# A change to a kernel

A Trainium2 kernel in raw Bass. Each change is traced through the code before it is run; then its result is given, and at the end why.

## The inputs

From the reference program:

~~~python
kernel_name = 'mk_seq_preln_d1_jaxref_r4_9ed6d1'
_drawn_inputs = setup_inputs
def setup_inputs(seed: int=0):
    np.random.seed(seed)
    _w = jnp.asarray
    def _L0_attn_setup():
        import jax, jax.numpy as jnp
        import numpy as np
        DIM = 256
        HEADS = 16
        DIM_HEAD = 64
        DIM_INNER = HEADS * DIM_HEAD
        def rms_norm(x, gamma):
            eps = 1e-12
            norm = jnp.maximum(jnp.linalg.norm(x, axis=-1, keepdims=True), eps)
            return x / norm * x.shape[-1] ** 0.5 * (gamma + 1.0)
        key = jax.random.key(seed)
        k1, k2, k3 = jax.random.split(key, 3)
        x = jax.random.normal(k1, (2, 512, DIM), dtype=jnp.float32)
        gamma = jnp.zeros((DIM,), dtype=jnp.float32)
        w_qkv = jax.random.normal(k2, (DIM, DIM_INNER * 3), dtype=jnp.float32) * DIM ** (-0.5)
        w_out = jax.random.normal(k3, (DIM_INNER, DIM), dtype=jnp.float32) * DIM_INNER ** (-0.5)
        return {'x': x, 'gamma': gamma, 'w_qkv': w_qkv, 'w_out': w_out}
    _L0_attn_in = _L0_attn_setup()
    def _L0_ffn_setup():
        import jax, jax.numpy as jnp
        import numpy as np
        NUM_EXPERTS = 8
        TOP_K = 2
        key = jax.random.key(seed)
        ks = jax.random.split(key, 4)
        B, S, H, F = (4, 1024, 256, 1024)
        x = jax.random.normal(ks[0], (B, S, H), dtype=jnp.float32)
        router_w = jax.random.normal(ks[1], (H, NUM_EXPERTS), dtype=jnp.float32) * 0.02
        w1 = jax.random.normal(ks[2], (H, F), dtype=jnp.float32) * 0.02
        b1 = jnp.zeros((F,), dtype=jnp.float32)
        w2 = jax.random.normal(ks[3], (F, H), dtype=jnp.float32) * 0.02
        b2 = jnp.zeros((H,), dtype=jnp.float32)
        return {'x': x, 'router_w': router_w, 'w1': w1, 'b1': b1, 'w2': w2, 'b2': b2}
    _L0_ffn_in = _L0_ffn_setup()
    _d = {'L0_attn_x': _L0_attn_in['x'], 'L0_attn_gamma': _L0_attn_in['gamma'], 'L0_attn_w_qkv': _L0_attn_in['w_qkv'], 'L0_attn_w_out': _L0_attn_in['w_out'], 'L0_ffn_router_w': _L0_ffn_in['router_w'], 'L0_ffn_w1': _L0_ffn_in['w1'], 'L0_ffn_b1': _L0_ffn_in['b1'], 'L0_ffn_w2': _L0_ffn_in['w2'], 'L0_ffn_b2': _L0_ffn_in['b2']}
    _x0 = _d['L0_attn_x']
    _d['L0_attn_x'] = jax.random.normal(jax.random.fold_in(jax.random.key(seed), 1), (8, 512, 256), dtype=_x0.dtype)
    del _x0
    return _d
def setup_inputs(seed=0):
    import zlib
    import numpy as np
    out = dict(_drawn_inputs(seed))
    spreads = {'L0_attn_gamma': (0.0, 0.416), 'L0_ffn_b1': (0.0, 0.1), 'L0_ffn_b2': (0.0, 0.1)}
    factors = {'L0_ffn_router_w': 8.0}
    for name, (base, spread) in spreads.items():
        noise = np.random.default_rng([zlib.crc32(name.encode()), seed]).standard_normal(out[name].shape)
        drawn = base * np.exp(spread * noise) if base else spread * noise
        out[name] = jnp.asarray(drawn.astype(out[name].dtype))
    for name, factor in factors.items():
        out[name] = (out[name] * factor).astype(out[name].dtype)
    return out
~~~

## The kernel

This version passes the check below. Parts that the changes do not touch are left out, as marked.

~~~python
from contextlib import ExitStack
import concourse.bass as bass
from concourse import mybir
F32 = mybir.dt.float32
F32R = mybir.dt.float32r
ALU = mybir.AluOpType
ACT = mybir.ActivationFunctionType
AX = mybir.AxisListType
P = 128
B, SEQ, D = 8, 512, 256
HEADS, DH = 16, 64
INNER = HEADS * DH
FF = 1024
EXPERTS = 8
TT = SEQ // P
KT = D // P
FT = FF // P
PAIRS = HEADS // 2
NPAIR = B * PAIRS
NHEAD = B * HEADS
NUNIT = 2 * NHEAD
SPB = 2 * HEADS
LN_EPS = 1e-5
RMS_EPS = 1e-12
SCALE = DH ** -0.5
FIRST_SLOT = -15
LAST_SLOT = NUNIT + 3
FFN_LN_SLOT = NUNIT - 5
PS_SCORE = (0, 2)
PS_PT = 4
PS_OUT = 6
PS_AUX = 7
PS_UP = (0, 1)
PS_XT = 2
PS_ROUTER = 4
PS_LAST_OUT = 7
PS_DOWN = (5, 6)
def plan_aux():
    plan, n_blocks, index = {}, 0, {}
    for slot in range(FIRST_SLOT, LAST_SLOT + 1):
        rel = slot % SPB
        b = slot // SPB
        task = None
        if rel % 4 == 3 and 0 <= (slot + 5) // 4 < NPAIR:
            task = ("q", (slot + 5) // 4)
        elif rel % 4 == 0 and 0 <= (slot + 4) // 4 < NPAIR:
            task = ("k", (slot + 4) // 4)
        elif rel % 8 == 5 and 1 <= (slot + 3) // 8 < NPAIR // 2:
            task = ("v", (slot + 3) // 8, 0)
        elif rel % 8 == 6 and 1 <= (slot + 2) // 8 < NPAIR // 2:
            task = ("v", (slot + 2) // 8, 1)
        elif slot in (1, 2):
            task = ("v", 0, slot - 1)
        elif rel in (25, 26) and 0 <= b + 1 < B:
            task = ("xt", b + 1, rel - 25)
        elif rel in (1, 2) and 0 < b <= B:
            task = ("out", 2 * (b - 1), rel - 1)
        elif rel in (9, 10) and 0 < b < B:
            task = ("out", 2 * (b - 1) + 1, rel - 9)
        if task:
            plan[slot] = (n_blocks, *task)
            index[task] = n_blocks
            n_blocks += 1
    last = [(n_blocks + part, "out", 2 * B - 1, part) for part in range(2)]
    index.update({(kind, *args): n for n, kind, *args in last})
    return plan, index, last
def layer_kernel(nc, x, gamma_cols, w_qkv, w_out, router_w, w1, b1_cols, w2, b2_rows, ident, out):
    aux_at, aux_index, last_out = plan_aux()
    x_v = x.rearrange("b (p t) d -> b p t d", t=TT)
    out_v = out.rearrange("b (p t) d -> b p t d", t=TT)
    x1_dram = nc.dram_tensor("x1_scratch", (B, P, TT, D), F32, kind="Internal").ap()
# ... lines 72 to 76 left out
    with ExitStack() as ctx:
        def sb(name, shape, dt, scope=ctx):
            return scope.enter_context(nc.sbuf_tensor(name, shape, dt))
        def sem(name):
            return ctx.enter_context(nc.semaphore(name))
        ps = ctx.enter_context(nc.psum_tensor("ps", [P, 8, 512], F32))
# ... lines 83 to 87 left out
        gain = sb("gain", [P, KT], F32)
        gamma_sb = sb("gamma_sb", [P, KT], F32)
        b1_sb = sb("b1_sb", [P, FT], F32)
        rw_sb = sb("rw_sb", [P, KT, EXPERTS], F32)
        rw_parts = sb("rw_parts", [P, KT, 2 * EXPERTS], F32R)
# ... lines 93 to 99 left out
        ln_norm = sb("ln_norm", [P, 3, TT], F32)
        ln_scale = sb("ln_scale", [P, TT], F32)
        wstage = sb("wstage", [P, 1024], F32)
        xbuf = sb("xbuf", [P, 2, TT, D], F32)
        xn = sb("xn", [P, TT, D], F32)
        xT = [sb("xT_hi", [P, KT, SEQ], F32R), sb("xT_lo", [P, KT, SEQ], F32R)]
        QL, QH, KH, KL = range(4)
        nat = sb("nat", [P, 4, SEQ], F32R)
        NPROB = 3
        prob = sb("prob", [P, NPROB, 1024], F32)
        pT = [sb("pT_hi", [P, 2, TT, SEQ], F32R), sb("pT_lo", [P, 2, TT, SEQ], F32R)]
        att = ctx.enter_context(ExitStack())
        NSTACK = 3
        stack = sb("stack", [P, NSTACK, 3, SEQ], F32R, att)
        vbuf = sb("vbuf", [P, 2, TT, 4, 2 * DH], F32R, att)
        wout = [sb("wout_hi", [P, PAIRS, D], F32R, att), sb("wout_lo", [P, PAIRS, D], F32R, att)]
        vlo_part = sb("vlo_part", [DH, SEQ], F32, att)
        att32 = sb("att32", [P, SEQ], F32, att)
        NATT = 7
        attT = [sb("attT_hi", [P, NATT, SEQ], F32R, att), sb("attT_lo", [P, NATT, SEQ], F32R, att)]
        negmax = sb("negmax", [P, 4, 2], F32, att)
        rowsum = sb("rowsum", [P, 4, 2], F32, att)
        rowinv = sb("rowinv", [P, 4, 2], F32, att)
        att.close()
        f_x1 = [xbuf[:, 0], prob[:, 0, :].rearrange("p (t d) -> p t d", t=TT), xbuf[:, 1]]
        f_x2 = xn
        f_xT = [(xT[0], nat[:, 0:2]), (xT[1], nat[:, 2:4])]
        f_h = [prob[:, 1, 0:SEQ], prob[:, 1, SEQ:2 * SEQ], prob[:, 2, 0:SEQ]]
# ... lines 128 to 146 left out
        ffn.close()
        s_const = sem("const_loaded")
        s_b2 = sem("b2_loaded")
        s_x = [sem(f"x_loaded{i}") for i in range(2)]
        s_wload = [sem(f"weights_loaded{i}") for i in range(3)]
        s_wstage = sem("ffn_weights_loaded")
        s_whi = sem("weights_hi")
        s_wlo = sem("weights_lo")
        s_half = sem("exponents_set")
        s_dve = sem("dve_step")
        s_var = sem("variance_ready")
        s_pow = sem("powers_ready")
        s_xn = sem("xn_ready")
# ... lines 160 to 174 left out
        s_aux = sem("aux_block_done")
        s_stack = [sem(f"head_stacked{i}") for i in range(NSTACK)]
        s_x1 = sem("x1_stored")
# ... lines 178 to 194 left out
        s_fo = sem("ffn_out_ready")
        s_out = [sem(f"out_stored{i}") for i in range(2)]
        block = ctx.enter_context(nc.Block())
        N_CONST = 5
        N_QKV_CHUNKS = 6
        N_CHUNKS = 12
        def weight_chunk(i):
            if i < 6:
                cols, k = i // 2, i % 2
                c = slice(cols * INNER, (cols + 1) * INNER)
                return wqkv_v[:, k, c], [w[:, k, c] for w in wqkv]
            if i < 8:
                c = slice((i - 6) * 4, (i - 6) * 4 + 4)
                return wout_v[:, c, :], [w[:, c, :].rearrange("p k n -> p (k n)") for w in wout]
            if i < 10:
                return w1_v[:, i - 8, :], [w[:, i - 8, :] for w in w1s]
            c = slice((i - 10) * 4, (i - 10) * 4 + 4)
            return w2_v[:, c, :], [w[:, c, :].rearrange("p k n -> p (k n)") for w in w2s]
        def weight_stage(i):
            return prob[:, i % NPROB, :] if i < N_QKV_CHUNKS else wstage[:, :]
        def wait_weight_loaded(eng, i):
            if i < N_QKV_CHUNKS:
                eng.wait_ge(s_wload[i % NPROB], 16 * (i // NPROB + 1))
            else:
                eng.wait_ge(s_wstage, 16 * (i - N_QKV_CHUNKS + 1))
        def weight_slots(slot):
            first = {-11: [0, 1], -8: [2, 3], 0: [4, 5], 10: [6], 14: [7]}
            if NUNIT - 6 <= slot < NUNIT - 2:
                return [8 + slot - (NUNIT - 6)]
            return first.get(slot, [])
        def ln_task(slot):
            if slot >= FFN_LN_SLOT:
                return (B, slot - FFN_LN_SLOT) if slot - FFN_LN_SLOT < 6 else None
            b, step = divmod(slot - 17, SPB)
            return (b + 1, step) if step < 7 and 0 <= b + 1 < B else None
        def stack_loads_before(slot_of_stack, head):
            return 48 * (head // NSTACK + 1)
        @block.sync
        def _(sp):
            sp.dma_start(xbuf[:, 0], x_v[0]).then_inc(s_x[0], 16)
            for i in range(NPROB):
                sp.dma_start(weight_stage(i), weight_chunk(i)[0]).then_inc(s_wload[i], 16)
            sp.dma_start(identity[:, :], ident).then_inc(s_const, 16)
            sp.dma_start(gamma_sb[:, :], gamma_cols).then_inc(s_const, 16)
            sp.dma_start(b1_sb[:, :], b1_cols).then_inc(s_const, 16)
            for k in range(KT):
                sp.dma_start(rw_sb[:, k, :], rw_v[:, k, :]).then_inc(s_const, 16)
            for i in range(NPROB, N_QKV_CHUNKS):
                sp.wait_ge(s_wlo, i - NPROB + 1)
                sp.dma_start(weight_stage(i), weight_chunk(i)[0]).then_inc(s_wload[i % NPROB], 16)
            for slot in range(FIRST_SLOT, LAST_SLOT + 1):
                b, rel = divmod(slot, SPB)
                if rel == 11 and 0 <= b - 1 < B:
                    sp.wait_ge(s_aux, aux_index[("out", 2 * (b - 1) + 1, 1)] + 1)
                    sp.dma_start(x1_dram[b - 1], xbuf[:, (b - 1) % 2]).then_inc(s_x1, 16)
                if rel == 12 and 1 <= b + 1 < B:
                    if b >= 1:
                        sp.wait_ge(s_x1, 16 * b)
                    sp.dma_start(xbuf[:, (b + 1) % 2], x_v[b + 1]).then_inc(s_x[(b + 1) % 2], 16)
                pair = (slot + 3) // 4
                if rel % 4 == 1 and 0 <= pair < NPAIR:
                    sp.wait_ge(s_aux, aux_index[("k", pair)] + 1)
                    for odd in range(2):
                        head = 2 * pair + odd
# ... lines 259 to 261 left out
                        if head >= NSTACK:
                            sp.wait_ge(s_score, 2 * (head - NSTACK) + 2)
                        sp.dma_start(dst[0:DH, 0:3, :], src[:, QH:KL + 1, :]).then_inc(s_stack[i], 16)
                        sp.dma_start(dst[DH:P, 0:1, :], src[:, QL:QL + 1, :]).then_inc(s_stack[i], 16)
                        sp.dma_start(dst[DH:P, 1:3, :], src[:, KH:KL + 1, :]).then_inc(s_stack[i], 16)
                if slot == FFN_LN_SLOT:
                    sp.wait_ge(s_x1, 16 * (B - 1))
                    sp.dma_start(f_x1[0], x1_dram[0]).then_inc(s_fx1[0], 16)
                for i in weight_slots(slot):
                    if i >= N_QKV_CHUNKS:
                        if i > N_QKV_CHUNKS:
                            sp.wait_ge(s_wlo, i)
                        sp.dma_start(weight_stage(i), weight_chunk(i)[0]).then_inc(s_wstage, 16)
            def load_x1(c):
                sp.dma_start(f_x1[c % 3], x1_dram[c]).then_inc(s_fx1[c % 3], 16)
            def store_out(c, part):
                sp.wait_ge(s_fo, 2 * c + part + 1)
                sp.dma_start(out_v[c][:, 2 * part:2 * part + 2], f_o[:, c % 2, 2 * part:2 * part + 2])\
                    .then_inc(s_out[c % 2], 16)
            sp.wait_ge(s_pt, NUNIT)
            load_x1(1)
            sp.wait_ge(s_score, NUNIT)
            sp.dma_start(b2_sb[:, :], b2_rows).then_inc(s_b2, 16)
            sp.wait_ge(s_aux, aux_index[("out", 2 * B - 1, 1)] + 1)
            sp.dma_start(x1_dram[B - 1], xbuf[:, (B - 1) % 2]).then_inc(s_x1, 16)
            sp.wait_ge(s_x1, 16 * B)
            load_x1(2)
            for c in range(B):
# ... lines 290 to 296 left out
        def _(pe):
            def products(dst, stationary, moving, first, last):
                terms = [(0, 0), (1, 0), (0, 1)]
                for n, (i, j) in enumerate(terms):
                    ins = pe.matmul(dst, stationary[i], moving[j], start=first and n == 0,
                                    stop=last and n == len(terms) - 1)
                return ins
            def scores(n):
                head, half = divmod(n, 2)
                i = head % NSTACK
                if half == 0:
                    pe.wait_ge(s_stack[i], stack_loads_before(i, head))
                if n >= 2:
                    pe.wait_ge(s_exp, n - 1)
                for j in range(2):
                    q0 = (2 * half + j) * P
                    dst = ps[:, PS_SCORE[n % 2] + j, :]
                    pe.matmul(dst, stack[:, i, 0, q0:q0 + P], stack[:, i, 1, :], start=True, stop=False)
                    ins = pe.matmul(dst, stack[:, i, 0, q0:q0 + P], stack[:, i, 2, :], start=False, stop=True)
                ins.then_inc(s_score, 1)
            def transpose_prob(n):
                pe.wait_ge(s_prob, n + 1)
                if n >= 1:
                    pe.wait_ge(s_ptlo, n)
                for j in range(2):
                    for k in range(TT):
                        ins = pe.transpose(ps[:, PS_PT + j, k * P:(k + 1) * P],
                                           prob[:, n % NPROB, j * SEQ + k * P:j * SEQ + (k + 1) * P],
                                           identity[:, :])
                ins.then_inc(s_pt, 1)
            def weighted_values(head, part):
                quad = head // 4
                if part == 0:
                    pe.wait_ge(s_ptlo, 2 * head + 2)
                    pe.wait_ge(s_aux, aux_index[("v", quad, 1)] + 1)
                    if head >= 1:
                        pe.wait_ge(s_head, head)
                for k in range(TT):
                    ins = pe.matmul(ps[:, PS_OUT, :], vbuf[:, quad % 2, k, head % 4, :],
                                    pT[part][:, head % 2, k, :], start=part == 0 and k == 0,
                                    stop=part == 1 and k == TT - 1)
                if part == 1:
                    ins.then_inc(s_pv, 1)
            def aux(block_no, kind, *args):
                if block_no >= 1:
                    pe.wait_ge(s_aux, block_no)
                bank = ps[:, PS_AUX, :]
                if kind == "xt":
                    b, k = args
                    pe.wait_ge(s_xn, b + 1)
                    if b == 0:
                        pe.wait_ge(s_const, 16 * N_CONST)
                    for t in range(TT):
                        ins = pe.transpose(bank[:, t * P:(t + 1) * P], xn[:, t, k * P:(k + 1) * P],
                                           identity[:, :])
                elif kind in "qk":
                    pair, = args
                    base = (kind == "k") * INNER + pair % PAIRS * P
                    pe.wait_ge(s_wlo, 2 if kind == "q" else 4)
                    for k in range(KT):
                        ins = products(bank, [w[:, k, base:base + P] for w in wqkv],
                                       [v[:, k, :] for v in xT], k == 0, k == KT - 1)
                elif kind == "v":
                    quad, part = args
                    base = 2 * INNER + quad % (PAIRS // 2) * 4 * DH
                    pe.wait_ge(s_wlo, 6)
                    for t in range(2):
                        c = (2 * part + t) * P
                        for k in range(KT):
                            ins = products(bank[:, t * D:(t + 1) * D], [v[:, k, c:c + P] for v in xT],
                                           [w[:, k, base:base + 4 * DH] for w in wqkv], k == 0, k == KT - 1)
                elif kind == "out":
                    half, part = args
                    pe.wait_ge(s_wlo, 8)
                    pe.wait_ge(s_att, 4 * half + 4)
                    for t in range(2):
                        c = (2 * part + t) * P
                        for j in range(4):
                            pair = 4 * half + j
                            ins = products(bank[:, t * D:(t + 1) * D],
                                           [a[:, pair % NATT, c:c + P] for a in attT],
                                           [w[:, pair % PAIRS, :] for w in wout], j == 0, j == 3)
                ins.then_inc(s_auxfull, 1)
            def transpose_x2(c):
                pe.wait_ge(s_fx2, c + 1)
                if c == 0:
                    pe.wait_ge(s_exp, NUNIT)
                else:
                    pe.wait_ge(s_fxtlo, c)
                for k in range(KT):
                    for t in range(TT):
                        ins = pe.transpose(ps[:, PS_XT + k, t * P:(t + 1) * P],
                                           f_x2[:, t, k * P:(k + 1) * P], identity[:, :])
                ins.then_inc(s_fxt, 1)
            def route(c):
                pe.wait_ge(s_fxtlo, c + 1)
                if c >= 1:
                    pe.wait_ge(s_frs, c)
                for k in range(KT):
                    for part in range(2):
                        ins = pe.matmul(ps[0:2 * EXPERTS, PS_ROUTER, :], rw_parts[:, k, :],
                                        f_xT[part][c % 2][:, k, :], start=k == 0 and part == 0,
                                        stop=k == KT - 1 and part == 1)
                ins.then_inc(s_frm, 1)
# ... lines 401 to 406 left out
            def up(c, f):
                n = c * FT + f
                if n >= 2:
                    pe.wait_ge(s_gelu, n - 1)
                for k in range(KT):
                    ins = products(ps[:, PS_UP[n % 2], :], [w[:, k, f * P:(f + 1) * P] for w in w1s],
                                   [v[c % 2][:, k, :] for v in f_xT], k == 0, k == KT - 1)
                ins.then_inc(s_up, 1)
            def down(c, tile):
                part, t = divmod(tile, 2)
                if c >= 1 and t == 0:
# ... lines 418 to 426 left out
            for slot in range(FIRST_SLOT, LAST_SLOT + 1):
                if 0 <= slot < NUNIT:
                    scores(slot)
                if slot in aux_at:
                    aux(*aux_at[slot])
                if 0 <= slot - 2 < NUNIT:
                    transpose_prob(slot - 2)
                if slot == NUNIT + 1:
                    transpose_x2(0)
                if 0 <= (slot - 4) // 2 < NHEAD:
                    weighted_values(*divmod(slot - 4, 2))
            route(0)
            pe.wait_ge(s_wlo, N_CHUNKS)
            for c in range(B):
                for f in range(FT):
                    up(c, f)
# ... lines 443 to 458 left out
        def _(act):
            def aux_hi(block_no, kind, *args):
                act.wait_ge(s_auxfull, block_no + 1)
                bank = ps[:, PS_AUX, :]
                if kind == "xt":
                    ins = act.activation(xT[0][:, args[1], :], bank, ACT.Copy, scale=gain[:, args[1]:args[1] + 1])
                elif kind == "q":
                    pair, = args
                    for head in (2 * pair - 2, 2 * pair - 1):
                        if head >= 0:
                            act.wait_ge(s_stack[head % NSTACK], stack_loads_before(head % NSTACK, head))
                    ins = act.activation(nat[:, QH, :], bank, ACT.Copy, scale=SCALE)
                elif kind == "k":
                    ins = act.activation(nat[:, KH, :], bank, ACT.Copy)
                elif kind == "v":
                    quad, part = args
                    ins = act.activation(vbuf[:, quad % 2, 2 * part:2 * part + 2, :, 0:DH],
                                         bank.rearrange("p (t h d) -> p t h d", t=2, h=4), ACT.Copy)
                ins.then_inc(s_auxhi, 1)
            def x2_hi(c):
                act.wait_ge(s_fxt, c + 1)
                act.activation(f_xT[0][c % 2][:, :, :], ps[:, PS_XT:PS_XT + 2, :], ACT.Copy).then_inc(s_fxthi, 1)
            for slot in range(FIRST_SLOT, LAST_SLOT + 1):
                if slot == NUNIT + 2:
                    x2_hi(0)
                for i in weight_slots(slot):
                    wait_weight_loaded(act, i)
                    act.activation(weight_chunk(i)[1][0], weight_stage(i), ACT.Copy).then_inc(s_whi, 1)
                if slot in aux_at and aux_at[slot][1] != "out":
                    aux_hi(*aux_at[slot])
                n = slot - 2
                if 0 <= n < NUNIT:
                    head, half = divmod(n, 2)
# ... lines 492 to 497 left out
                if part == 1 and 0 <= head < NHEAD:
                    act.wait_ge(s_pv, head + 1)
                    act.activation(vlo_part[:, :], ps[DH:P, PS_OUT, :], ACT.Copy).then_inc(s_vlo, 1)
                n = slot
                if 0 <= n < NUNIT:
                    act.wait_ge(s_max, n + 1)
                    if n >= NPROB:
                        act.wait_ge(s_pt, n - NPROB + 1)
                    for j in range(2):
                        ins = act.activation(prob[:, n % NPROB, j * SEQ:(j + 1) * SEQ],
# ... lines 508 to 510 left out
            def copy_logits(c):
                act.wait_ge(s_frm, c + 1)
                act.activation(r_logitT[:, :], ps[0:2 * EXPERTS, PS_ROUTER, :], ACT.Copy).then_inc(s_flt, 1)
            def router_exp(c):
                act.wait_ge(s_frs, c + 1)
                act.activation(r_exp[:, :, :], r_shift[:, :, :], ACT.Exp).then_inc(s_fre, 1)
# ... lines 517 to 532 left out
        def _(pool):
            pool.memset(half_pos[:, :], 0.5).then_inc(s_half, 1)
            pool.memset(half_neg[:, :], -0.5).then_inc(s_half, 1)
            pool.wait_ge(s_half, 2)
            def powers(n):
                pool.wait_ge(s_var, n + 1)
                pool.tensor_tensor(ln_std[:, :], ln_mv[:, :, 1], half_pos[:, :], ALU.pow)
                pool.tensor_tensor(ln_rstd[:, :], ln_veps[:, :], half_neg[:, :], ALU.pow).then_inc(s_pow, 1)
            def times(dst, src, scalar):
                return pool.tensor_scalar(dst, src, scalar, 1.0, ALU.mult, ALU.mult)
            for slot in range(FIRST_SLOT, LAST_SLOT + 2):
                n = slot - 1
                if 0 <= n < NUNIT:
                    pool.wait_ge(s_inv, n + 1)
                    for j in range(2):
                        p = prob[:, n % NPROB, j * SEQ:(j + 1) * SEQ]
                        ins = times(p, p, rowinv[:, n % 4, j:j + 1])
                    ins.then_inc(s_prob, 1)
                task = ln_task(slot)
                if task and task[1] == 4:
                    powers(task[0])
                pair, r = divmod(slot - 8, 4)
                if r == 0 and 0 <= pair < NPAIR:
                    pool.wait_ge(s_head, 2 * pair + 2)
                    if pair >= NATT:
                        pool.wait_ge(s_aux, aux_index[("out", (pair - NATT) // 4, 1)] + 1)
                    pool.tensor_scalar(attT[0][:, pair % NATT, :], att32[:, :], 1.0, 1.0, ALU.mult, ALU.mult)\
                        .then_inc(s_atthi, 1)
                    pool.wait_ge(s_atthi, pair + 1)
                    pool.tensor_tensor(attT[1][:, pair % NATT, :], att32[:, :], attT[0][:, pair % NATT, :],
                                       ALU.subtract).then_inc(s_att, 1)
            for c in range(B):
                for f in range(FT):
                    n = c * FT + f
                    pool.wait_ge(s_gelu, n + 1)
                    if c >= 1 and f == 0:
                        pool.wait_ge(s_down, 2 * c)
                    pool.tensor_scalar(f_hT[0][:, f, :], f_h[n % 3], 1.0, 1.0, ALU.mult, ALU.mult)\
                        .then_inc(s_hhi, 1)
                    if c == 0 and f == 4:
                        powers(B + 1)
                if c + 2 < B:
                    powers(B + c + 2)
        @block.vector
        def _(dve):
            chain = [0]
            def link(ins):
                chain[0] += 1
                ins.then_inc(s_dve, 1)
                dve.wait_ge(s_dve, chain[0])
            def statistics_step(src, t, last):
                link(dve.bn_stats(ln_stats[:, t, :], src))
                link(dve.bn_aggr(ln_mv[:, t, :], ln_stats[:, t, :]))
                if last:
                    dve.tensor_scalar(ln_veps[:, :], ln_mv[:, :, 1], LN_EPS, None, ALU.add).then_inc(s_var, 1)
            def attention_scale():
                root = float(D) ** 0.5
# ... lines 590 to 593 left out
                link(dve.scalar_tensor_tensor(ln_scale[:, :], ln_rstd[:, :], root, ln_norm[:, 2, :],
                                              ALU.mult, ALU.mult))
            def normalise(dst, src, t, scale):
                return dve.tensor_scalar(dst, src, ln_mv[:, t, 0:1], scale[:, t:t + 1], ALU.subtract, ALU.mult)
            def lo(dst, full, hi, scale=None):
                if scale is None:
                    return dve.tensor_tensor(dst, full, hi, ALU.subtract)
                return dve.scalar_tensor_tensor(dst, full, scale, hi, ALU.mult, ALU.subtract)
            def aux_done(block_no, kind, *args):
                bank = ps[:, PS_AUX, :]
                if kind == "out":
                    half, part = args
                    dve.wait_ge(s_auxfull, block_no + 1)
                    if half % 2 == 1:
                        dve.wait_ge(s_aux, aux_index[("out", half - 1, 1)] + 1)
                    dst = xbuf[:, half // 2 % 2, 2 * part:2 * part + 2, :].rearrange("p t d -> p (t d)")
                    dve.tensor_tensor(dst, bank, dst, ALU.add).then_inc(s_aux, 1)
                    return
                hi_no = sum(1 for k in range(block_no + 1) if aux_kind[k] != "out")
                dve.wait_ge(s_auxhi, hi_no)
                if kind == "xt":
                    k = args[1]
                    ins = lo(xT[1][:, k, :], bank, xT[0][:, k, :], gain[:, k:k + 1])
                elif kind == "q":
                    ins = lo(nat[:, QL, :], bank, nat[:, QH, :], SCALE)
                elif kind == "k":
                    ins = lo(nat[:, KL, :], bank, nat[:, KH, :])
                else:
                    quad, part = args
                    v = vbuf[:, quad % 2, 2 * part:2 * part + 2, :, :]
                    ins = lo(v[:, :, :, DH:2 * DH], bank.rearrange("p (t h d) -> p t h d", t=2, h=4),
                             v[:, :, :, 0:DH])
                ins.then_inc(s_aux, 1)
            aux_kind = [t[1] for t in sorted(aux_at.values())] + ["out"] * len(last_out)
            def ffn_stats(c, t):
                if t == 0:
                    dve.wait_ge(s_fx1[c % 3], 16 * (c // 3 + 1))
                statistics_step(f_x1[c % 3][:, t, :], t, t == TT - 1)
# ... lines 632 to 638 left out
            def ffn_split(c):
                dve.wait_ge(s_fxthi, c + 1)
                lo(f_xT[1][c % 2][:, :, :], ps[:, PS_XT:PS_XT + 2, :], f_xT[0][c % 2][:, :, :]).then_inc(s_fxtlo, 1)
            for slot in range(FIRST_SLOT, LAST_SLOT + 1):
                n = slot
                if 0 <= n < NUNIT:
                    dve.wait_ge(s_score, n + 1)
                    dve.tensor_reduce(negmax[:, n % 4, :], ps[:, PS_SCORE[n % 2]:PS_SCORE[n % 2] + 2, :],
                                      AX.X, ALU.max, negate=True).then_inc(s_max, 1)
                n = slot - 1
                if 0 <= n < NUNIT:
                    dve.wait_ge(s_exp, n + 1)
                    dve.reciprocal(rowinv[:, n % 4, :], rowsum[:, n % 4, :]).then_inc(s_inv, 1)
                if slot in aux_at:
                    aux_done(*aux_at[slot])
                n = slot - 2
                if 0 <= n < NUNIT:
                    head, half = divmod(n, 2)
# ... lines 657 to 664 left out
                if part == 1 and 0 <= head < NHEAD:
                    dve.wait_ge(s_vlo, head + 1)
                    if head >= 2 and head % 2 == 0:
                        dve.wait_ge(s_att, head // 2)
                    dve.tensor_tensor(att32[head % 2 * DH:(head % 2 + 1) * DH, :], ps[0:DH, PS_OUT, :],
                                      vlo_part[:, :], ALU.add).then_inc(s_head, 1)
                for i in weight_slots(slot):
                    if i == 0:
                        dve.wait_ge(s_const, 16 * N_CONST)
                        dve.tensor_scalar(gain[:, :], gamma_sb[:, :], 1.0, None, ALU.add)
                        link(dve.tensor_copy(rw_parts[:, :, 0:EXPERTS], rw_sb[:, :, :]))
                        link(lo(rw_parts[:, :, EXPERTS:], rw_sb[:, :, :], rw_parts[:, :, 0:EXPERTS]))
                    dve.wait_ge(s_whi, i + 1)
                    hi_part, lo_part = weight_chunk(i)[1]
                    lo(lo_part, weight_stage(i), hi_part).then_inc(s_wlo, 1)
                task = ln_task(slot)
                if task:
                    b, step = task
                    xb = xbuf[:, b % 2]
                    if step == 0 and b == B:
                        dve.wait_ge(s_fx1[0], 16)
                    elif step == 0:
                        dve.wait_ge(s_x[b % 2], 16 * (b // 2 + 1))
                    if step < 4:
                        statistics_step(xb[:, step, :], step, step == 3)
                    elif step == 5 and b == B:
# ... lines 691 to 694 left out
                    elif step == 6:
                        for t in range(TT):
                            ins = normalise(xn[:, t, :], xb[:, t, :], t, ln_scale)
                        ins.then_inc(s_xn, 1)
            def routing_shift(c):
                dve.wait_ge(s_frt, c + 1)
# ... lines 701 to 763 left out
def kernel(**inputs):
# ... lines 765 to 767 left out
    get = lambda name: np.asarray(inputs[name])
# ... lines 769 to 782 left out
    args = [nc.dram_tensor(k, v.shape, mybir.dt.from_np(v.dtype), kind="ExternalInput").ap()
            for k, v in arrays.items()]
    out = nc.dram_tensor("out_y", (B, SEQ, D), F32, kind="ExternalOutput").ap()
# ... lines 786 to 789 left out
~~~

## The check

Each version is built for the chip and then run in the instruction-level simulator with its race detector on. The run must end, and the outputs must be finite and agree with the reference within bounds. A version can fail by a data race, a semaphore race, a deadlock, NaN or inf, wrong values, a read of memory that it has not written, or a refusal by the build. The simulator fills memory that was never written with NaN and refuses most reads of bytes that still belong to an earlier tile. The race detector takes semaphore waits and drains, with what follows from them, as order. Queue order serves between TensorE's matmuls and transposes, except in the row-tile case below; on another engine it does not order a compute instruction's write after an earlier compute instruction's read, whatever the distance. It also counts as data races, when nothing orders them, two engines on one PSUM bank and 32-partition quadrant, reads included; two matmuls from different row tiles of one tiling mode into one bank and quadrant; and two Pool instructions in which different Q7 cores both read or both write the same 16 partitions, the cores being counted from each operand's start partition. A wait on an engine's compute instruction covers its earlier compute instructions. Most reads of SBUF or PSUM bytes last written under another tensor's name are refused, padding included.

## Change 1, to the kernel above

~~~diff
--- before.py
+++ after.py
@@ -36,34 +36,31 @@
 PS_LAST_OUT = 7
 PS_DOWN = (5, 6)
 def plan_aux():
-    plan, n_blocks, index = {}, 0, {}
+    plan, index = {}, {}
+    def add(slot, *task):
+        index[task] = len(index)
+        plan.setdefault(slot, []).append((index[task], *task))
     for slot in range(FIRST_SLOT, LAST_SLOT + 1):
-        rel = slot % SPB
-        b = slot // SPB
-        task = None
+        b, rel = divmod(slot, SPB)
         if rel % 4 == 3 and 0 <= (slot + 5) // 4 < NPAIR:
-            task = ("q", (slot + 5) // 4)
-        elif rel % 4 == 0 and 0 <= (slot + 4) // 4 < NPAIR:
-            task = ("k", (slot + 4) // 4)
-        elif rel % 8 == 5 and 1 <= (slot + 3) // 8 < NPAIR // 2:
-            task = ("v", (slot + 3) // 8, 0)
-        elif rel % 8 == 6 and 1 <= (slot + 2) // 8 < NPAIR // 2:
-            task = ("v", (slot + 2) // 8, 1)
-        elif slot in (1, 2):
-            task = ("v", 0, slot - 1)
-        elif rel in (25, 26) and 0 <= b + 1 < B:
-            task = ("xt", b + 1, rel - 25)
-        elif rel in (1, 2) and 0 < b <= B:
-            task = ("out", 2 * (b - 1), rel - 1)
-        elif rel in (9, 10) and 0 < b < B:
-            task = ("out", 2 * (b - 1) + 1, rel - 9)
-        if task:
-            plan[slot] = (n_blocks, *task)
-            index[task] = n_blocks
-            n_blocks += 1
-    last = [(n_blocks + part, "out", 2 * B - 1, part) for part in range(2)]
-    index.update({(kind, *args): n for n, kind, *args in last})
-    return plan, index, last
+            add(slot, "q", (slot + 5) // 4)
+        if rel % 4 == 0 and 0 <= (slot + 4) // 4 < NPAIR:
+            add(slot, "k", (slot + 4) // 4)
+        if rel % 8 in (5, 6) and 1 <= (slot + 3) // 8 < NPAIR // 2:
+            add(slot, "v", (slot + 3) // 8, rel % 8 - 5)
+        if slot in (1, 2):
+            add(slot, "v", 0, slot - 1)
+        if rel in (25, 26) and b + 1 < B:
+            add(slot, "xt", b + 1, rel - 25)
+        if rel in (25, 26) and 0 <= b:
+            add(slot, "out", 2 * b, rel - 25)
+        if rel in (1, 2) and 0 < b:
+            add(slot, "out", 2 * b - 2, rel + 1)
+        if rel in (9, 10, 17, 18) and 0 < b < B:
+            add(slot, "out", 2 * b - 1, (9, 10, 17, 18).index(rel))
+    for tile in range(TT):
+        add(LAST_SLOT + 1, "out", 2 * B - 1, tile)
+    return plan, index, plan.pop(LAST_SLOT + 1)
 def layer_kernel(nc, x, gamma_cols, w_qkv, w_out, router_w, w1, b1_cols, w2, b2_rows, ident, out):
     aux_at, aux_index, last_out = plan_aux()
     x_v = x.rearrange("b (p t) d -> b p t d", t=TT)
@@ -100,7 +97,8 @@
         ln_norm = sb("ln_norm", [P, 3, TT], F32)
         ln_scale = sb("ln_scale", [P, TT], F32)
         wstage = sb("wstage", [P, 1024], F32)
-        xbuf = sb("xbuf", [P, 2, TT, D], F32)
+        xin = sb("xin", [P, TT, D], F32)
+        xres = sb("xres", [P, TT, D], F32)
         xn = sb("xn", [P, TT, D], F32)
         xT = [sb("xT_hi", [P, KT, SEQ], F32R), sb("xT_lo", [P, KT, SEQ], F32R)]
         QL, QH, KH, KL = range(4)
@@ -121,7 +119,7 @@
         rowsum = sb("rowsum", [P, 4, 2], F32, att)
         rowinv = sb("rowinv", [P, 4, 2], F32, att)
         att.close()
-        f_x1 = [xbuf[:, 0], prob[:, 0, :].rearrange("p (t d) -> p t d", t=TT), xbuf[:, 1]]
+        f_x1 = [xin[:, :, :], prob[:, 0, :].rearrange("p (t d) -> p t d", t=TT), xres[:, :, :]]
         f_x2 = xn
         f_xT = [(xT[0], nat[:, 0:2]), (xT[1], nat[:, 2:4])]
         f_h = [prob[:, 1, 0:SEQ], prob[:, 1, SEQ:2 * SEQ], prob[:, 2, 0:SEQ]]
@@ -147,11 +145,12 @@
         ffn.close()
         s_const = sem("const_loaded")
         s_b2 = sem("b2_loaded")
-        s_x = [sem(f"x_loaded{i}") for i in range(2)]
-        s_wload = [sem(f"weights_loaded{i}") for i in range(3)]
-        s_wstage = sem("ffn_weights_loaded")
+        s_x = sem("x_loaded")
+        s_xres = sem("residual_loaded")
+        s_wload = [sem(f"weights_loaded{i}") for i in range(4)]
         s_whi = sem("weights_hi")
         s_wlo = sem("weights_lo")
+        s_wlo_pool = sem("weights_lo_pool")
         s_half = sem("exponents_set")
         s_dve = sem("dve_step")
         s_var = sem("variance_ready")
@@ -195,8 +194,10 @@
         s_fo = sem("ffn_out_ready")
         s_out = [sem(f"out_stored{i}") for i in range(2)]
         block = ctx.enter_context(nc.Block())
+        EARLY_BANKS = (7, 6, 4, 5, 7)
+        def aux_bank(block_no):
+            return EARLY_BANKS[block_no] if block_no < len(EARLY_BANKS) else PS_AUX
         N_CONST = 5
-        N_QKV_CHUNKS = 6
         N_CHUNKS = 12
         def weight_chunk(i):
             if i < 6:
@@ -210,18 +211,26 @@
                 return w1_v[:, i - 8, :], [w[:, i - 8, :] for w in w1s]
             c = slice((i - 10) * 4, (i - 10) * 4 + 4)
             return w2_v[:, c, :], [w[:, c, :].rearrange("p k n -> p (k n)") for w in w2s]
+        stage_of = [0, 1, 2, 3, 0, 1] + [3] * (N_CHUNKS - 6)
+        nth_in_stage = [stage_of[:i].count(stage_of[i]) for i in range(N_CHUNKS)]
+        POOL_CHUNKS = (2, 3)
+        slot_of_chunks = {-8: [0, 1, 2, 3], -3: [4, 5], 12: [6], 18: [7]}
+        slot_of_chunks.update({NUNIT - 6 + i: [8 + i] for i in range(4)})
         def weight_stage(i):
-            return prob[:, i % NPROB, :] if i < N_QKV_CHUNKS else wstage[:, :]
+            return prob[:, stage_of[i], :] if stage_of[i] < NPROB else wstage[:, :]
         def wait_weight_loaded(eng, i):
-            if i < N_QKV_CHUNKS:
-                eng.wait_ge(s_wload[i % NPROB], 16 * (i // NPROB + 1))
+            eng.wait_ge(s_wload[stage_of[i]], 16 * (nth_in_stage[i] + 1))
+        def wait_weight_split(eng, i):
+            if i in POOL_CHUNKS:
+                eng.wait_ge(s_wlo_pool, i - POOL_CHUNKS[0] + 1)
             else:
-                eng.wait_ge(s_wstage, 16 * (i - N_QKV_CHUNKS + 1))
+                eng.wait_ge(s_wlo, i + 1 - sum(j < i for j in POOL_CHUNKS))
+        def load_weight(sp, i):
+            if nth_in_stage[i]:
+                wait_weight_split(sp, max(j for j in range(i) if stage_of[j] == stage_of[i]))
+            sp.dma_start(weight_stage(i), weight_chunk(i)[0]).then_inc(s_wload[stage_of[i]], 16)
         def weight_slots(slot):
-            first = {-11: [0, 1], -8: [2, 3], 0: [4, 5], 10: [6], 14: [7]}
-            if NUNIT - 6 <= slot < NUNIT - 2:
-                return [8 + slot - (NUNIT - 6)]
-            return first.get(slot, [])
+            return slot_of_chunks.get(slot, [])
         def ln_task(slot):
             if slot >= FFN_LN_SLOT:
                 return (B, slot - FFN_LN_SLOT) if slot - FFN_LN_SLOT < 6 else None
@@ -231,26 +240,30 @@
             return 48 * (head // NSTACK + 1)
         @block.sync
         def _(sp):
-            sp.dma_start(xbuf[:, 0], x_v[0]).then_inc(s_x[0], 16)
-            for i in range(NPROB):
-                sp.dma_start(weight_stage(i), weight_chunk(i)[0]).then_inc(s_wload[i], 16)
+            sp.dma_start(xin[:, :, :], x_v[0]).then_inc(s_x, 16)
+            load_weight(sp, 0)
+            load_weight(sp, 1)
             sp.dma_start(identity[:, :], ident).then_inc(s_const, 16)
             sp.dma_start(gamma_sb[:, :], gamma_cols).then_inc(s_const, 16)
+            for i in range(2, 4):
+                load_weight(sp, i)
             sp.dma_start(b1_sb[:, :], b1_cols).then_inc(s_const, 16)
             for k in range(KT):
                 sp.dma_start(rw_sb[:, k, :], rw_v[:, k, :]).then_inc(s_const, 16)
-            for i in range(NPROB, N_QKV_CHUNKS):
-                sp.wait_ge(s_wlo, i - NPROB + 1)
-                sp.dma_start(weight_stage(i), weight_chunk(i)[0]).then_inc(s_wload[i % NPROB], 16)
+            for i in range(4, 7):
+                load_weight(sp, i)
             for slot in range(FIRST_SLOT, LAST_SLOT + 1):
                 b, rel = divmod(slot, SPB)
-                if rel == 11 and 0 <= b - 1 < B:
-                    sp.wait_ge(s_aux, aux_index[("out", 2 * (b - 1) + 1, 1)] + 1)
-                    sp.dma_start(x1_dram[b - 1], xbuf[:, (b - 1) % 2]).then_inc(s_x1, 16)
-                if rel == 12 and 1 <= b + 1 < B:
+                if rel == 24 and b + 2 < B:
+                    sp.wait_ge(s_xn, b + 2)
+                    sp.dma_start(xin[:, :, :], x_v[b + 2]).then_inc(s_x, 16)
+                if rel == 19 and 1 <= b < B:
+                    sp.wait_ge(s_aux, aux_index[("out", 2 * b - 1, TT - 1)] + 1)
+                    sp.dma_start(x1_dram[b - 1], xres[:, :, :]).then_inc(s_x1, 16)
+                if rel == 20 and 0 <= b < B:
                     if b >= 1:
                         sp.wait_ge(s_x1, 16 * b)
-                    sp.dma_start(xbuf[:, (b + 1) % 2], x_v[b + 1]).then_inc(s_x[(b + 1) % 2], 16)
+                    sp.dma_start(xres[:, :, :], x_v[b]).then_inc(s_xres, 16)
                 pair = (slot + 3) // 4
                 if rel % 4 == 1 and 0 <= pair < NPAIR:
                     sp.wait_ge(s_aux, aux_index[("k", pair)] + 1)
@@ -265,13 +278,12 @@
                         sp.dma_start(dst[DH:P, 0:1, :], src[:, QL:QL + 1, :]).then_inc(s_stack[i], 16)
                         sp.dma_start(dst[DH:P, 1:3, :], src[:, KH:KL + 1, :]).then_inc(s_stack[i], 16)
                 if slot == FFN_LN_SLOT:
-                    sp.wait_ge(s_x1, 16 * (B - 1))
+                    sp.wait_ge(s_xn, B)
+                    sp.wait_ge(s_x1, 16)
                     sp.dma_start(f_x1[0], x1_dram[0]).then_inc(s_fx1[0], 16)
-                for i in weight_slots(slot):
-                    if i >= N_QKV_CHUNKS:
-                        if i > N_QKV_CHUNKS:
-                            sp.wait_ge(s_wlo, i)
-                        sp.dma_start(weight_stage(i), weight_chunk(i)[0]).then_inc(s_wstage, 16)
+                for i in weight_slots(slot - 2):
+                    if i + 1 in range(7, N_CHUNKS):
+                        load_weight(sp, i + 1)
             def load_x1(c):
                 sp.dma_start(f_x1[c % 3], x1_dram[c]).then_inc(s_fx1[c % 3], 16)
             def store_out(c, part):
@@ -282,8 +294,8 @@
             load_x1(1)
             sp.wait_ge(s_score, NUNIT)
             sp.dma_start(b2_sb[:, :], b2_rows).then_inc(s_b2, 16)
-            sp.wait_ge(s_aux, aux_index[("out", 2 * B - 1, 1)] + 1)
-            sp.dma_start(x1_dram[B - 1], xbuf[:, (B - 1) % 2]).then_inc(s_x1, 16)
+            sp.wait_ge(s_aux, aux_index[("out", 2 * B - 1, TT - 1)] + 1)
+            sp.dma_start(x1_dram[B - 1], xres[:, :, :]).then_inc(s_x1, 16)
             sp.wait_ge(s_x1, 16 * B)
             load_x1(2)
             for c in range(B):
@@ -338,9 +350,10 @@
                 if part == 1:
                     ins.then_inc(s_pv, 1)
             def aux(block_no, kind, *args):
-                if block_no >= 1:
-                    pe.wait_ge(s_aux, block_no)
-                bank = ps[:, PS_AUX, :]
+                done = block_no if block_no >= len(EARLY_BANKS) else min(block_no // 2 * 2, 2)
+                if done:
+                    pe.wait_ge(s_aux, done)
+                bank = ps[:, aux_bank(block_no), :]
                 if kind == "xt":
                     b, k = args
                     pe.wait_ge(s_xn, b + 1)
@@ -352,30 +365,30 @@
                 elif kind in "qk":
                     pair, = args
                     base = (kind == "k") * INNER + pair % PAIRS * P
-                    pe.wait_ge(s_wlo, 2 if kind == "q" else 4)
+                    wait_weight_split(pe, 1 if kind == "q" else 3)
+                    if kind == "k":
+                        pe.wait_ge(s_whi, 4)
                     for k in range(KT):
                         ins = products(bank, [w[:, k, base:base + P] for w in wqkv],
                                        [v[:, k, :] for v in xT], k == 0, k == KT - 1)
                 elif kind == "v":
                     quad, part = args
                     base = 2 * INNER + quad % (PAIRS // 2) * 4 * DH
-                    pe.wait_ge(s_wlo, 6)
+                    wait_weight_split(pe, 5)
                     for t in range(2):
                         c = (2 * part + t) * P
                         for k in range(KT):
                             ins = products(bank[:, t * D:(t + 1) * D], [v[:, k, c:c + P] for v in xT],
                                            [w[:, k, base:base + 4 * DH] for w in wqkv], k == 0, k == KT - 1)
                 elif kind == "out":
-                    half, part = args
-                    pe.wait_ge(s_wlo, 8)
+                    half, tile = args
+                    wait_weight_split(pe, 7)
                     pe.wait_ge(s_att, 4 * half + 4)
-                    for t in range(2):
-                        c = (2 * part + t) * P
-                        for j in range(4):
-                            pair = 4 * half + j
-                            ins = products(bank[:, t * D:(t + 1) * D],
-                                           [a[:, pair % NATT, c:c + P] for a in attT],
-                                           [w[:, pair % PAIRS, :] for w in wout], j == 0, j == 3)
+                    for j in range(4):
+                        pair = 4 * half + j
+                        ins = products(bank[:, 0:D],
+                                       [a[:, pair % NATT, tile * P:(tile + 1) * P] for a in attT],
+                                       [w[:, pair % PAIRS, :] for w in wout], j == 0, j == 3)
                 ins.then_inc(s_auxfull, 1)
             def transpose_x2(c):
                 pe.wait_ge(s_fx2, c + 1)
@@ -427,8 +440,8 @@
             for slot in range(FIRST_SLOT, LAST_SLOT + 1):
                 if 0 <= slot < NUNIT:
                     scores(slot)
-                if slot in aux_at:
-                    aux(*aux_at[slot])
+                for block_of_aux in aux_at.get(slot, []):
+                    aux(*block_of_aux)
                 if 0 <= slot - 2 < NUNIT:
                     transpose_prob(slot - 2)
                 if slot == NUNIT + 1:
@@ -436,7 +449,7 @@
                 if 0 <= (slot - 4) // 2 < NHEAD:
                     weighted_values(*divmod(slot - 4, 2))
             route(0)
-            pe.wait_ge(s_wlo, N_CHUNKS)
+            wait_weight_split(pe, N_CHUNKS - 1)
             for c in range(B):
                 for f in range(FT):
                     up(c, f)
@@ -459,7 +472,7 @@
         def _(act):
             def aux_hi(block_no, kind, *args):
                 act.wait_ge(s_auxfull, block_no + 1)
-                bank = ps[:, PS_AUX, :]
+                bank = ps[:, aux_bank(block_no), :]
                 if kind == "xt":
                     ins = act.activation(xT[0][:, args[1], :], bank, ACT.Copy, scale=gain[:, args[1]:args[1] + 1])
                 elif kind == "q":
@@ -484,8 +497,9 @@
                 for i in weight_slots(slot):
                     wait_weight_loaded(act, i)
                     act.activation(weight_chunk(i)[1][0], weight_stage(i), ACT.Copy).then_inc(s_whi, 1)
-                if slot in aux_at and aux_at[slot][1] != "out":
-                    aux_hi(*aux_at[slot])
+                for block_of_aux in aux_at.get(slot, []):
+                    if block_of_aux[1] != "out":
+                        aux_hi(*block_of_aux)
                 n = slot - 2
                 if 0 <= n < NUNIT:
                     head, half = divmod(n, 2)
@@ -551,11 +565,16 @@
                 task = ln_task(slot)
                 if task and task[1] == 4:
                     powers(task[0])
+                for i in weight_slots(slot):
+                    if i in POOL_CHUNKS:
+                        pool.wait_ge(s_whi, i + 1)
+                        hi_part, lo_part = weight_chunk(i)[1]
+                        pool.tensor_tensor(lo_part, weight_stage(i), hi_part, ALU.subtract).then_inc(s_wlo_pool, 1)
                 pair, r = divmod(slot - 8, 4)
                 if r == 0 and 0 <= pair < NPAIR:
                     pool.wait_ge(s_head, 2 * pair + 2)
                     if pair >= NATT:
-                        pool.wait_ge(s_aux, aux_index[("out", (pair - NATT) // 4, 1)] + 1)
+                        pool.wait_ge(s_aux, aux_index[("out", (pair - NATT) // 4, TT - 1)] + 1)
                     pool.tensor_scalar(attT[0][:, pair % NATT, :], att32[:, :], 1.0, 1.0, ALU.mult, ALU.mult)\
                         .then_inc(s_atthi, 1)
                     pool.wait_ge(s_atthi, pair + 1)
@@ -600,14 +619,16 @@
                     return dve.tensor_tensor(dst, full, hi, ALU.subtract)
                 return dve.scalar_tensor_tensor(dst, full, scale, hi, ALU.mult, ALU.subtract)
             def aux_done(block_no, kind, *args):
-                bank = ps[:, PS_AUX, :]
+                bank = ps[:, aux_bank(block_no), :]
                 if kind == "out":
-                    half, part = args
+                    half, tile = args
                     dve.wait_ge(s_auxfull, block_no + 1)
-                    if half % 2 == 1:
-                        dve.wait_ge(s_aux, aux_index[("out", half - 1, 1)] + 1)
-                    dst = xbuf[:, half // 2 % 2, 2 * part:2 * part + 2, :].rearrange("p t d -> p (t d)")
-                    dve.tensor_tensor(dst, bank, dst, ALU.add).then_inc(s_aux, 1)
+                    if half % 2 == 0:
+                        dve.wait_ge(s_xres, 16 * (half // 2 + 1))
+                    else:
+                        dve.wait_ge(s_aux, aux_index[("out", half - 1, tile)] + 1)
+                    dve.tensor_tensor(xres[:, tile, :], bank[:, 0:D], xres[:, tile, :], ALU.add)\
+                        .then_inc(s_aux, 1)
                     return
                 hi_no = sum(1 for k in range(block_no + 1) if aux_kind[k] != "out")
                 dve.wait_ge(s_auxhi, hi_no)
@@ -624,7 +645,7 @@
                     ins = lo(v[:, :, :, DH:2 * DH], bank.rearrange("p (t h d) -> p t h d", t=2, h=4),
                              v[:, :, :, 0:DH])
                 ins.then_inc(s_aux, 1)
-            aux_kind = [t[1] for t in sorted(aux_at.values())] + ["out"] * len(last_out)
+            aux_kind = [task[0] for task in aux_index]
             def ffn_stats(c, t):
                 if t == 0:
                     dve.wait_ge(s_fx1[c % 3], 16 * (c // 3 + 1))
@@ -649,8 +670,8 @@
                 if 0 <= n < NUNIT:
                     dve.wait_ge(s_exp, n + 1)
                     dve.reciprocal(rowinv[:, n % 4, :], rowsum[:, n % 4, :]).then_inc(s_inv, 1)
-                if slot in aux_at:
-                    aux_done(*aux_at[slot])
+                for block_of_aux in aux_at.get(slot, []):
+                    aux_done(*block_of_aux)
                 n = slot - 2
                 if 0 <= n < NUNIT:
                     head, half = divmod(n, 2)
@@ -668,23 +689,25 @@
                         dve.wait_ge(s_att, head // 2)
                     dve.tensor_tensor(att32[head % 2 * DH:(head % 2 + 1) * DH, :], ps[0:DH, PS_OUT, :],
                                       vlo_part[:, :], ALU.add).then_inc(s_head, 1)
+                if slot == -9:
+                    dve.wait_ge(s_const, 16 * N_CONST)
+                    dve.tensor_scalar(gain[:, :], gamma_sb[:, :], 1.0, None, ALU.add)
+                    link(dve.tensor_copy(rw_parts[:, :, 0:EXPERTS], rw_sb[:, :, :]))
+                    link(lo(rw_parts[:, :, EXPERTS:], rw_sb[:, :, :], rw_parts[:, :, 0:EXPERTS]))
                 for i in weight_slots(slot):
-                    if i == 0:
-                        dve.wait_ge(s_const, 16 * N_CONST)
-                        dve.tensor_scalar(gain[:, :], gamma_sb[:, :], 1.0, None, ALU.add)
-                        link(dve.tensor_copy(rw_parts[:, :, 0:EXPERTS], rw_sb[:, :, :]))
-                        link(lo(rw_parts[:, :, EXPERTS:], rw_sb[:, :, :], rw_parts[:, :, 0:EXPERTS]))
+                    if i in POOL_CHUNKS:
+                        continue
                     dve.wait_ge(s_whi, i + 1)
                     hi_part, lo_part = weight_chunk(i)[1]
                     lo(lo_part, weight_stage(i), hi_part).then_inc(s_wlo, 1)
                 task = ln_task(slot)
                 if task:
                     b, step = task
-                    xb = xbuf[:, b % 2]
+                    xb = xin[:, :, :]
                     if step == 0 and b == B:
                         dve.wait_ge(s_fx1[0], 16)
                     elif step == 0:
-                        dve.wait_ge(s_x[b % 2], 16 * (b // 2 + 1))
+                        dve.wait_ge(s_x, 16 * (b + 1))
                     if step < 4:
                         statistics_step(xb[:, step, :], step, step == 3)
                     elif step == 5 and b == B:
~~~

### Trace

1. The diff, in order.
   - `plan_aux`: a slot may hold several blocks. "out" is split into four tiles, at rel 25, 26, 1, 2 (even halves) and 9, 10, 17, 18 (odd halves). The last half is popped from `LAST_SLOT + 1`.
   - Buffers: `xbuf` becomes `xin` and `xres`; `f_x1` follows.
   - Semaphores: `s_x` becomes single; `s_xres` and `s_wlo_pool` are new; `s_wload` has 4 entries; `s_wstage` goes.
   - `EARLY_BANKS = (7, 6, 4, 5, 7)` for blocks 0 to 4.
   - Weights: `stage_of`, new slots, chunks 2 and 3 split on Pool, `load_weight`.
   - Sync queue: new order of loads; `xin`, `xres` and x1 traffic at rel 24, 20, 19.
   - PE: early waits, new weight waits, one tile per "out" block.
   - ACT: block lists. Pool: two splits and a later attT wait.
   - DVE: `xres` addition, `aux_kind`, constants at slot -9, chunk skipping, `xin` in the norm.

2. Plan by hand. SPB is 32. Slot -7 (b=-1, rel 25) gives block 0 = xt(0,0); -6 gives 1 = xt(0,1); -5 gives 2 = q0; -4 gives 3 = k0; -1 gives 4 = q1; 0 gives 5 = k1; slots 1, 2 give v(0,·). Slot -3 has rel%8 = 5, but (slot+3)//8 = 0 and is rejected. At slots 25 and 26 come xt(1,·), then out(0,0) and out(0,1); at 33 and 34 out(0,2) and out(0,3); at 41, 42, 49, 50 out(1,0..3). Last: 249, 250 give out(14,0..1), 257, 258 give out(14,2..3), and out(15,0..3) is popped. For v part 1, slot 6 gives 9//8 = 1, equal to the old 8//8. Each task has one index, and `aux_kind` reads the dict in insertion order, which is index order.

3. Do the early banks collide? Blocks 0 and 1 wait for no `s_aux` and use banks 7 and 6. Blocks 2 and 3 wait for 2 and use 4 and 5. Block 4 returns to bank 7 with `done = min(4, 2)` = 2, after block 0's ACT and DVE reads, since DVE waits for `s_auxhi` first. Block 5 waits for 5. `transpose_prob(0)` writes banks 4 and 5 at slot 2, and `weighted_values(0, 0)` writes bank 6 at slot 4. Both follow PE's wait for 5. The PSUM page of the Trainium skill asks for a guard by bank and quadrant; these waits give one. q0 needs both xT halves, which `s_aux` ≥ 2 covers.

4. Weights. `stage_of` is [0,1,2,3,0,1,3,3,3,3,3,3]. DVE splits in order 0, 1, 4, 5, 6, 7, ..., so `s_wlo` reads 1, 2, 3, 4, 5, 6 after them. `wait_weight_split` gives chunk 1: 2; chunk 5: 6-2 = 4; chunk 7: 6; chunk 11: 10. Pool gives 1 and 2 for chunks 2 and 3. ACT makes the hi parts in order 0..11, so `s_whi` ≥ i+1 is right.
   Stage reuse: load 4 waits for `s_wlo` ≥ 1, load 5 for 2, load 6 for `s_wlo_pool` ≥ 2. Each split had waited for ACT's hi copy, so ACT's read is covered too. Load 7 comes at slot 14 after split 6; load 8 at 20; loads 9, 10, 11 at 252, 253, 254.

5. Can the late loads deadlock? ACT at slot 251 needs chunk 9, issued by the sync queue at its slot 252. Before that the queue waits at 251 for `s_xn` ≥ 8 (normalise at slot 215) and `s_x1` ≥ 16, then at 252 for split 8, done on DVE at slot 250. Nothing there needs slot 251. At the start, loads 4 to 6 hold the queue until the slot -8 splits, whose inputs, with the constants, were all issued earlier. This closes.

6. Does `prob` pass safely from weights to probabilities? Exp 0 and 1 overwrite chunks 4 and 5, read by DVE at slot -3. ACT waits for `s_max` 1 and 2, which come later on DVE. Exp 2 overwrites `prob[:, 2]`, read by Pool for chunk 2. PE's k0 waits for `s_wlo_pool` ≥ 2, and ACT waits for k0's `s_auxfull`, so the read lies behind that chain. ACT's own earlier read is behind Pool's `s_whi` wait.

7. Pool operands are [128, 1024] in SBUF from partition 0, with an F32R output as in the existing `attT[1]` subtraction. The same core serves each 16 partitions throughout.

8. `gain` moves to slot -9. ACT uses it at block 0, after PE's wait for `s_xn` ≥ 1. That increment is step 6 of the same slot, after `gain` on DVE, so it covers it. DVE's own read comes behind the `link` waits.

9. `xin`. x_v[0] raises `s_x` to 16. At slot -8 the queue waits for `s_xn` ≥ 1 and loads x_v[1], giving 32, which DVE awaits at slot 17. A middle trip, b=3: wait for `s_xn` ≥ 5, load x_v[5]; DVE wants 16·6 = 96, the sixth load. The last is b=5. At slot 251 `xin` takes x1_dram[0] after `s_xn` ≥ 8. All reads precede the increments awaited.

10. `xres`. Slot 20 loads x_v[0], `s_xres` = 16, and out(0,·) waits for 16. out(1,tile) waits for out(0,tile)'s `s_aux`, ordering the same-engine read after write. Slot 51 stores after out(1,3); slot 52 waits for `s_x1` ≥ 16 before loading x_v[1]. For b=7, slot 243 stores batch 6 and slot 244 waits for 112. Batch 7 is stored after out(15,3), then `s_x1` ≥ 128 guards `load_x1(2)`. DRAM write before read is covered by these waits.

11. Does spreading "out" break attT's seven slots? Pair 7 (Pool slot 36) waits for out(0,3) at slot 34. Pair 11 (slot 52) waits for out(1,3) at slot 50. Pair 59 (slot 244) waits for out(13,3) at 242, and pair 63 (slot 260) for out(14,3) at 258. DVE's later `s_att` wait for pair 11's successor head comes after slot 50, so no cycle forms.

12. Two blocks in slot 25: PE waits for xt's DVE step before out. ACT handles only xt and DVE handles both; DVE's earlier waits in that slot concern `scores(25)`, issued before the blocks, and slot 24's exp. No cycle. A tile's 256 columns fit half a bank.

13. The emission of `last_out` (now four entries) is in lines left out, including those around `finish`; how it is walked is not visible. Line 282's wait and the Pool wait are both updated to `TT - 1`. Space: `xin` plus `xres` is 8192 bytes per partition, as `xbuf` was.

14. Weighing: no printed line leaves an access unordered or a wait unmet. The riskiest new access is `EARLY_BANKS` sending block 4 back to bank 7 with `s_aux` ≥ 2 only; `done = block_no if block_no >= len(EARLY_BANKS) else min(block_no // 2 * 2, 2)` closes it, because 2 means blocks 0 and 1 are fully read. The remaining doubt is the unseen walk over `last_out`. The forecast is a pass.

Verdict before the run: it passes the check (chance of passing: 84 in 100).

### Result

The version passed the check.

## Why change 1 passed

A near version deadlocked:

~~~text
DeadlockException: Deadlock detected!
simulate(): machine quiescent with 29 timeline(s) still parked — deadlock:
  core 0 I-10847: parked on SemWait { wait: SyncWait { sync_type: semaphore, id: 132, ant_name: Some("head_stacked0"), wait_mode: sem_ge_imm, wait_value: Some(240), wait_reg: None }, receive_overhead_ns: 4 }
  core 0 I-127: parked on SemWait { wait: SyncWait { sync_type: semaphore, id: 135, ant_name: Some("x1_stored"), wait_mode: sem_ge_imm, wait_value: Some(16), wait_reg: None }, receive_overhead_ns: 0 }
[cut]
~~~

From that version to this one:

~~~diff
--- before.py
+++ after.py
@@ -215,5 +215,5 @@
         nth_in_stage = [stage_of[:i].count(stage_of[i]) for i in range(N_CHUNKS)]
         POOL_CHUNKS = (2, 3)
-        slot_of_chunks = {-8: [0, 1, 2, 3], -3: [4, 5], 12: [6], 14: [7]}
+        slot_of_chunks = {-8: [0, 1, 2, 3], -3: [4, 5], 12: [6], 18: [7]}
         slot_of_chunks.update({NUNIT - 6 + i: [8 + i] for i in range(4)})
         def weight_stage(i):
@@ -261,8 +261,8 @@
                     sp.wait_ge(s_aux, aux_index[("out", 2 * b - 1, TT - 1)] + 1)
                     sp.dma_start(x1_dram[b - 1], xres[:, :, :]).then_inc(s_x1, 16)
-                if rel == 20 and b + 1 < B:
-                    if b >= 0:
-                        sp.wait_ge(s_x1, 16 * (b + 1))
-                    sp.dma_start(xres[:, :, :], x_v[b + 1]).then_inc(s_xres, 16)
+                if rel == 20 and 0 <= b < B:
+                    if b >= 1:
+                        sp.wait_ge(s_x1, 16 * b)
+                    sp.dma_start(xres[:, :, :], x_v[b]).then_inc(s_xres, 16)
                 pair = (slot + 3) // 4
                 if rel % 4 == 1 and 0 <= pair < NPAIR:
~~~

The easiest place to break was the single residual buffer `xres` on the in-order sync queue. In this kernel a load of `xres` waits for the store of the previous batch, and that store is issued by the same queue.

In this version the load at rel 20 is `x_v[b]`, guarded by `sp.wait_ge(s_x1, 16 * b)` only when `b >= 1`. Slot 20 therefore loads batch 0 without waiting. Slot 51 stores batch 0 after out(1,3), planned for slot 50. Slot 52 then waits for 16, whose store is already issued. At b=7, slot 243 stores batch 6 and slot 244 waits for 112.

The near version loaded `x_v[b + 1]` behind `16 * (b + 1)`. At slot 20 (b=0) it waited for 16, but the only store that could supply it sat at slot 51 of that queue. The message shows `x1_stored` parked at 16. It also shows `head_stacked0` parked at 240: 48·(12//3+1) = 240, head 12, pair 6, whose stack loads come at slot 21, behind the stuck wait.

The rule, from code and message: a queue cannot pass a wait whose increment comes from a later instruction of its own. In the passing version the sync-queue waits for `s_x1` traced here follow the stores they count.

On a chip. No chip run of this version is shown, and a pass in the simulator leaves that open.

The trace in hindsight. Step 10 decided it: it puts the load at slot 20, the store at slot 51 and the wait at slot 52, in that order. It treated this as data ordering and did not ask whether stack loads behind those waits could starve. They do not: pair 13's loads are at slot 49, ahead of slot 51, and pair 14's at slot 53 serve scores from slot 56.

One false reference, step 13: "Line 282's wait". That diff hunk starts at 282 with `load_x1(1)`; the changed `s_aux` wait is three lines lower. The same step names `finish`, which appears in no printed line.

Step 13 left the walk over `last_out` open and step 7 assumed the unprinted `wqkv` declarations; the pass settles both for the simulator.

To carry over. When a change moves a buffer's reload and its store on one in-order DMA queue, check with real slot numbers that every wait for a store comes after that store on the queue, and which other loads sit behind the wait.
